# A change to a kernel

A Trainium2 kernel in raw Bass. Each change is traced through the code before it is run; then its result is given, and at the end why.

## The inputs

From the reference program:

~~~python
kernel_name = 'mk_gnn_ffn_d2_gnn_r16_5e4a3f'
~~~

The reference program's inputs, by name, type and shape:

~~~text
x: float32 [3125, 256]
src: int32 [53125]
dst: int32 [53125]
L0_gnn_Wl0: float32 [256, 512]
L0_gnn_bl0: float32 [512]
L0_gnn_Wr0: float32 [256, 512]
L0_gnn_gamma0: float32 [512]
L0_gnn_beta0: float32 [512]
L0_gnn_Wl1: float32 [512, 512]
L0_gnn_bl1: float32 [512]
L0_gnn_Wr1: float32 [512, 512]
L0_gnn_gamma1: float32 [512]
L0_gnn_beta1: float32 [512]
L0_gnn_Wl2: float32 [512, 256]
L0_gnn_bl2: float32 [256]
L0_gnn_Wr2: float32 [512, 256]
L0_gnn_gamma2: float32 [256]
L0_gnn_beta2: float32 [256]
L0_ffn_W_fx: float32 [256, 512]
L0_ffn_b_fx: float32 [512]
L0_ffn_W_x: float32 [256, 512]
L0_ffn_b_x: float32 [512]
L0_ffn_W_slice: float32 [64, 64]
L0_ffn_b_slice: float32 [64]
L0_ffn_W_q: float32 [64, 64]
L0_ffn_W_k: float32 [64, 64]
L0_ffn_W_v: float32 [64, 64]
L0_ffn_W_out: float32 [512, 256]
L0_ffn_b_out: float32 [256]
L0_ffn_temperature: float32 [1, 8, 1, 1]
L1_gnn_W1: float32 [256, 256]
L1_gnn_b1: float32 [256]
L1_gnn_W2: float32 [256, 256]
L1_gnn_b2: float32 [256]
L1_gnn_a: float32 [1]
L1_ffn_Wr: float32 [256, 8]
L1_ffn_br: float32 [8]
L1_ffn_ln_g: float32 [8, 256]
L1_ffn_ln_b: float32 [8, 256]
L1_ffn_W1: float32 [8, 256, 1024]
L1_ffn_b1: float32 [8, 1024]
L1_ffn_W2: float32 [8, 1024, 256]
L1_ffn_b2: float32 [8, 256]
~~~

## The kernel

This version passes the check below. Parts that the changes do not touch are left out, as marked.

~~~python
import concourse.bass as bass
from concourse import mybir
from contextlib import ExitStack, contextmanager
P = 128
N = 3125
EDGES = 53125
F = 256
HID = 512
T = -(-N // P)
TAIL = N - (T - 1) * P
BT = 5
NB = T // BT
BC = BT * P
HB = BC // 2
# ... lines 15 to 21 left out
EPS = 1e-5
# ... lines 23 to 25 left out
EXPERTS, EH = 8, 1024
# ... lines 27 to 33 left out
ALU, ACT, AX = mybir.AluOpType, mybir.ActivationFunctionType, mybir.AxisListType
class Order:
    def __init__(self, eng, sem):
        self.eng, self.sem, self.base, self.n, self.turn, self.per = eng, sem, 0, 0, None, 0
    def mark(self, ins):
        ins.then_inc(self.sem, 1)
        self.n += 1
    def settle(self):
        if self.turn is None:
            self.eng.wait_ge(self.sem, self.base + self.n)
        else:
            self.eng.wait_ge(self.sem, self.turn * self.per + (self.base + self.n))
    @contextmanager
    def loop(self, count, per):
        self.base, self.n = self.base + self.n, 0
        with self.eng.Fori(0, count) as i:
            self.turn, self.per = i, per
            yield i
            assert self.n == per, (self.n, per)
        self.base, self.n, self.turn = self.base + count * per, 0, None
    @contextmanager
    def loop_from(self, first, end, per):
        self.base, self.n = self.base + self.n - first * per, 0
        with self.eng.Fori(first, end) as i:
            self.turn, self.per = i, per
            yield i
            assert self.n == per, (self.n, per)
        self.base, self.n, self.turn = self.base + end * per, 0, None
def build(nc, x, src, dst, w, out):
    ctx = ExitStack()
    with ctx:
# ... lines 65 to 70 left out
        def runs(ap, **k):
            return ap.rearrange("p (a b) -> p a b", **k)
# ... lines 73 to 81 left out
        harena = sb("harena", [P, 12864])
        tarena = sb("tarena", [P, 4 * T * P])
        xrows = sb("xrows", [P, T, F])
        wl = sb("wl", [P, 2048])
        wr = sb("wr", [P, 2048])
        feat = sb("feat", [P, 4, BC])
        late = sb("late", [P, T * P])
        wxs = sb("wxs", [P, 2, HID])
        ident = sb("ident", [P, P])
        ident16 = sb("ident16", [P, P], fp16)
        ones = sb("ones", [P, P])
        ones16 = sb("ones16", [P, P], fp16)
        tri = sb("tri", [P, P])
        ln_st = sb("ln_st", [P, T, 6])
        ln_mv = sb("ln_mv", [P, T, 2])
        ln_r = sb("ln_r", [P, T])
        ln_s = sb("ln_s", [P, T])
# ... lines 99 to 103 left out
        amax = sb("amax", [P, T])
        sc = sb("sc", [P, 4])
        sc1 = sb("sc1", [1, 4])
        slice_bias = sb("slice_bias", [1, HID])
        chunk = [ring[:, :].bitcast(fp16)[:, q * BT * BC:(q + 1) * BT * BC].rearrange("p (s c) -> p s c", s=BT)
# ... lines 109 to 116 left out
        ps = ctx.enter_context(nc.psum_tensor("ps", [P, 8, 512], fp32))
# ... lines 118 to 146 left out
        urow = feat[:, 2:4, :].rearrange("p a b -> p (a b)").rearrange("p (t c) -> p t c", c=F)
# ... lines 148 to 159 left out
        hrec = harena[:, 11824:11824 + 3 * HEADS].rearrange("p (s h) -> p s h", s=3)
        bout = harena[:, 9472:9472 + F]
        bias_rep = harena[:, 11848:11848 + HID]
        weight_sum = late[:, 2600:2600 + HID]
        zero_row = harena[0:1, 9728:9728 + HID]
        wout = wl[0:DH, :].rearrange("p (h o) -> p h o", h=HEADS)
        wfx = wr[:, 0:1024].rearrange("p (d c) -> p d c", d=2)
        wconv = [wr[:, 1024 + k * 512:1536 + k * 512].rearrange("p (d c) -> p d c", d=2) for k in range(2)]
        bconv = [late[:, k * F:(k + 1) * F] for k in range(2)]
# ... lines 169 to 175 stand in the diff
            conv_halves.append((runs(h16[:, c0:c0 + T * (F + 2)], a=T), runs(h16[:, c0 + T * (F + 2):c0 + T * (2 * F + 2)], a=T)))
        wsquare = late[:, 530:532]
        wnorm = late[:, 532:534]
        wroute = late[:, 600:600 + 2 * EXPERTS].rearrange("p (d e) -> p d e", d=2)
        broute = late[0:1, 616:616 + EXPERTS]
        evec_in = late[0:96, 640:640 + P]
        evec = late[:, 768:768 + 96]
        xn = runs(tarena[:, T * F:2 * T * F], a=T)
        got = [runs(tarena[:, k * T * F:(k + 1) * T * F], a=T) for k in range(2)]
        w1e = [ring[:, s * 4096:s * 4096 + 2048].rearrange("p (d h) -> p d h", d=2) for s in range(2)]
        w2e = [ring[:, s * 4096 + 2048:(s + 1) * 4096].rearrange("p (k o) -> p k o", k=EK) for s in range(2)]
        hT = [harena[:, s * 2048:(s + 1) * 2048].rearrange("p (k n) -> p k n", k=EK) for s in range(2)]
        xin = [runs(harena[:, 4096 + s * CT * F:4096 + (s + 1) * CT * F], a=CT) for s in range(2)]
        xeT = [runs(harena[:, 5120 + s * 2 * CAP:5120 + (s + 1) * 2 * CAP], a=2) for s in range(2)]
        yrow = [runs(harena[:, 6144 + s * CT * F:6144 + (s + 1) * CT * F], a=CT) for s in range(2)]
# ... lines 191 to 198 stand in the diff
        trash_i = harena[:, 9920:9921].bitcast(i32)
        rank, total, ends, starts = (harena[:, 9928 + k * EXPERTS:9928 + (k + 1) * EXPERTS] for k in range(4))
        chunks_i = harena[:, 9960:9960 + EXPERTS].bitcast(i32)
        chunk_no_i = harena[0:1, 9968:9968 + CHUNKS].bitcast(i32)
        chunk_no, chunk_of = harena[0:1, 10000:10000 + CHUNKS], harena[0:1, 10032:10032 + CHUNKS]
        passed = harena[0:1, 10064:10064 + CHUNKS * EXPERTS].rearrange("p (c e) -> p c e", c=CHUNKS)
        consts_ready, filled, edges_in, x_in, zero_ready, zeroed, vec_in = map(sem, (
            "consts_ready", "filled", "edges_in", "x_in", "zero_ready", "zeroed", "vec_in"))
        fold_in, fold_pe, fold_dve = map(sem, ("fold_in", "fold_pe", "fold_dve"))
# ... lines 208 to 210 left out
        chunk_in = [sem(f"chunk_in{q}") for q in range(NB)]
        chunk_used = [sem(f"chunk_used{q}") for q in range(NB)]
        wr_in, wl_in, wr1_in, wl1_in, w2_in = map(sem, ("wr_in", "wl_in", "wr1_in", "wl1_in", "w2_in"))
        dve_order, pool_order = sem("dve_order"), sem("pool_order")
        ln_var, ln_std, bn_done = map(sem, ("ln_var", "ln_std", "bn_done"))
# ... lines 216 to 222 left out
        deg, degdone = fresh("agg0", "deg", "degdone")
# ... lines 224 to 228 left out
        c_ones, c_square, c_norm, c_sum, c_deg, c_hi, c_read, c_h, c_x = fresh(
            "conv", "ones", "squares", "norms", "squares_summed", "degrees", "hi", "sums_read", "hidden", "x")
        r_rows, r_tps, r_tcp, r_lg, r_lgc = fresh("route", "rows", "transposed", "copied", "logits", "logits_copied")
        r_dve, r_pe, r_act, r_trash = fresh("route", "dve", "pe", "act", "trash")
        e_vec_out, tok_zeroed, e_xn, tok_sorted = fresh("expert", "vectors_stored", "rows_zeroed", "rows", "rows_sorted")
# ... lines 234 to 267 left out
        def before(i):
            return 2 if i >= 1 else 1
        DIMS = [(2, 4), (4, 4), (4, 2)]
        PASSES = [1, 2, 1]
        FIRST = [0, NB, 3 * NB, 4 * NB]
        @block.sync
        def _(sp):
# ... lines 275 to 280 left out
            sp.dma_start(xrows[:, 0:T - 1, :], x[0:(T - 1) * P, :].rearrange("(t p) d -> p t d", p=P)).then_inc(x_in, 16)
            sp.dma_start(xrows[0:TAIL, T - 1, :], x[(T - 1) * P:N, :]).then_inc(x_in, 16)
# ... lines 283 to 295 left out
            with sp.Fori(0, NG // LOOK - 1) as i:
                for s in range(LOOK):
                    sp.wait_ge(compared, LOOK * i + (s + 1))
                    sp.dma_start(krow[:, s, :], key_rows[bass.ds(i * (LOOK * GE) + (s + LOOK) * GE, GE)].partition_broadcast(P)).then_inc(krow_in[s], 16)
            sp.wait_ge(scattered, NG * GQ * 16)
            def load_chunks(table, b, done):
                for q in range(NB):
                    sp.wait_ge(chunk_used[q], done)
                    sp.dma_start(chunk_flat[q], table[:, bass.ds(b, 1), q * BT * BC:(q + 1) * BT * BC].rearrange("p o e -> p (o e)")).then_inc(chunk_in[q], 16)
# ... lines 305 to 313 left out
            for q in range(NB):
                sp.wait_ge(chunk_used[q], FIRST[3] + 4 * NB + 1)
            sp.wait_ge(r_act, 2)
            for k0, k1, c0 in ((0, EK, 0), (EK, EK + 2, 64), (EK + 2, EV, 80)):
                sp.dma_start(evec_rows[:, :, k0:k1].rearrange("e p k -> p e k"),
                             evec[:, c0:c0 + EXPERTS * (k1 - k0)].rearrange("p (e k) -> p e k", e=EXPERTS), allow_slow_non_contiguous=True).then_inc(e_vec_out, 16)
            sp.wait_ge(e_vec_out, 16 * 3)
            sp.wait_ge(r_dve, 3)
            def load_rows(c, s):
# ... lines 323 to 327 left out
                sp.dma_start(xin[s], tok_in[bass.ds(c * CAP, CAP), :].rearrange("(i p) d -> p i d", p=P)).then_inc(e_in[s], 16)
# ... lines 329 to 332 left out
            def store_chunk(c, s):
                sp.dma_start(tok_out[bass.ds(c * CAP, CAP), :].rearrange("(i p) d -> p i d", p=P), yrow[s]).then_inc(y_out[s], 16)
# ... lines 335 to 358 left out
        def _(pool):
# ... lines 360 to 425 left out
            rows, tps = conv[0:2]
# ... lines 427 to 449 left out
        def _(act):
            def wait(s, value):
                act.wait_ge(s, value)
                if not isinstance(value, int):
                    act.nop(nofuse=True)
# ... lines 455 to 471 left out
            def ln_sqrt(k):
                wait(ln_var, k)
                nc.scalar.activation(ln_s[:, :], ln_r[:, :], ACT.Sqrt).then_inc(ln_std, 1)
            def bn_sqrt(k, n):
                wait(ln_var, k)
                nc.scalar.activation(bn_k[:, 1, 0:n], bn_k[:, 0, 0:n], ACT.Sqrt).then_inc(ln_std, 1)
            def products_done(l, b, fo, nfo):
                _, _, _, _, _, rps, rdone = ent[l]
                wait(rps, b * nfo + (fo + 2))
# ... lines 481 to 484 left out
            wait(vec_in, 16 * 9)
            wait(zeroed, 16 * (NB + 1))
            wait(tok_zeroed, 16 * 3)
            wait(fold_dve, 5)
            rows, hi, lo, tps, tcopied, rps, rdone = ent[0]
            hh, _ = halves(F)
            with act.Fori(0, NB) as b:
                for i in range(BT):
                    wait(rows, b * BT + (i + 1))
                    nc.scalar.activation(hh[:, bass.ds(b * BT + i, 1), :], urow[:, i:i + 1, :], ACT.Copy, scale=LN_SCALE).then_inc(hi, 1)
                wait(tps, b + 2)
                wait(rps, b * 4 + 1)
                nc.scalar.activation(feat[:, 0:2, :], ps[:, 0:4, :].rearrange("p (f k) c -> p f (k c)", f=2)[:, :, 0:BC], ACT.Copy).then_inc(tcopied, 1)
                for fo in range(4):
                    products_done(0, b, fo, 4)
            with act.Fori(0, NB) as b:
                for q in range(NB):
                    store, s = astore[q % 2], q % 2
                    wait(ad_out[s], b * (16 * (3 - s)) + 16 * (q // 2 + 1))
                    for i in range(BT):
                        n = q * BT + i
                        wait(ad_ps, b * (NB * BT) + (n + 1))
                        nc.scalar.activation(store[:, i, :], ps16[:, 6 + n % 2, 0:BC], ACT.Copy).then_inc(ad_sb, 1)
                    wait(ad_sb, b * (NB * BT) + ((q + 1) * BT + 1))
                    act.dma_start(ad[:, q, bass.ds(b * (BT * BC), BT * BC)], store.rearrange("p i c -> p (i c)")).then_inc(ad_out[s], 16)
            bn_sqrt(2, 4)
            for l in (1, 2):
                rows, hi, lo, tps, tcopied, rps, rdone = ent[l]
                nfo = DIMS[l][1]
                hh, _ = halves(HID)
                wait(bn_done, l)
                if l == 1:
                    wait(sc_ready, 1)
                with act.Fori(0, NB) as b:
                    wait(tps, b * BT + 1)
                    wait(rps, b * nfo + 1)
                    for f in range(4):
                        nc.scalar.activation(feat[:, f, :], tfeat[:, f, nodes(b)], ACT.Relu,
                                             bias=bn_k[:, 3, f:f + 1], scale=bn_k[:, 0, f:f + 1]).then_inc(rows, 1)
                    for i in range(BT):
                        wait(tps, b * BT + (i + 2))
                        t = bass.ds(b * BT + i, 1)
                        if l == 1:
                            nc.scalar.activation(hh[:, t, :], ps[:, i % 4:i % 4 + 1, :], ACT.Copy, scale=sc[:, 0:1]).then_inc(hi, 1)
# ... lines 529 to 532 left out
                if l == 2:
                    hh, _ = halves(F)
                    wait(sc_ready, 2)
                    with act.Fori(0, T) as t:
                        nc.scalar.activation(hh[:, bass.ds(t, 1), :], stage_rows[:, bass.ds(t, 1), :], ACT.Copy, scale=sc[:, 0:1]).then_inc(tcopied, 1)
                bn_sqrt(2 + l, nfo)
            rows, lo, tps = ent[3]
            wait(bn_done, 3)
            with act.Fori(0, NB) as b:
                wait(tps, b * BT + 1)
                for f in range(2):
                    nc.scalar.activation(feat[:, f, :], tfeat[:, f, nodes(b)], ACT.Relu,
                                         bias=bn_k[:, 3, f:f + 1], scale=bn_k[:, 0, f:f + 1]).then_inc(rows, 1)
# ... lines 546 to 550 left out
            def transposed_copy(b, i, tps, tcp, bank, columns, base=0):
                wait(tps, b * BT + (base + BT + i + 1))
                nc.scalar.activation(columns, ps[:, bank, 0:F].rearrange("p (f c) -> p f c", f=2), ACT.Copy).then_inc(tcp, 1)
            def f_copy(t, i):
                wait(f_tps, t + 1)
                nc.scalar.activation(feat[:, 0:2, i * P:(i + 1) * P], ps[:, 7, 0:F].rearrange("p (f c) -> p f c", f=2), ACT.Copy).then_inc(f_tcp, 1)
            def f_exps(t, i):
                wait(f_sub, t + 2)
                nc.scalar.activation(logit[:, i % 3, :], logit[:, i % 3, :], ACT.Exp).then_inc(f_exp, 1)
            def f_weights(t, i):
                wait(f_used, t + (BT + 1))
                nc.scalar.activation(tfeat[:, :, bass.ds(t * P, P)], ps[:, 2 + i % 2, :].rearrange("p (k c) -> p k c", k=4), ACT.Copy).then_inc(f_swc, 1)
            three_stages(act.Fori(1, NB), f_copy, f_exps, f_weights)
            wait(f_dve, 6)
            nc.scalar.activation(att, att, ACT.Exp, scale=DH ** -0.5).then_inc(f_act, 1)
            wait(f_swc, T + 2)
            with act.Fori(0, NB) as b:
                for i in range(BT):
                    wait(f_rps, b * BT + (i + 1))
                    nc.scalar.activation(feat[:, :, i * P:(i + 1) * P], tfeat[:, :, bass.ds(b * BC + i * P, P)], ACT.Copy).then_inc(f_slot, 1)
            ln_sqrt(6)
            wait(c_sum, 1)
            nc.scalar.activation(wnorm, ps[:, 7, 200:202], ACT.Sqrt, scale=float(F)).then_inc(c_norm, 1)
            def conv_rows(k):
                _, tps, tcp, xps, hi, _ = conv
                def copy(t, i):
                    wait(tps, t + (k * T + BT + 1))
                    nc.scalar.activation(feat[:, 0:2, i * P:(i + 1) * P], ps[:, i % 2, 0:F].rearrange("p (f c) -> p f c", f=2), ACT.Copy).then_inc(tcp, 1)
                def high(t, i):
                    wait(xps, t + (k * T + 1))
                    nc.scalar.activation(conv_halves[0][0][:, bass.ds(t, 1), 0:F], ps[:, 2 + i % 2, 0:F].unsqueeze(1), ACT.Copy, scale=sc[:, 0:1]).then_inc(hi, 1)
                wait(sc_ready, 3 + k)
                three_stages(act.Fori(1, NB), copy, high, nothing)
            for c in range(4):
                if c == 0:
                    wait(c_ones, 2)
                if c % 2 == 0:
                    conv_rows(c // 2)
                    with act.Fori(0, NB) as b:
                        wait(c_deg, b + (c // 2 * NB + 1))
# ... lines 591 to 601 stand in the diff
            nc.scalar.activation(evec, ps[:, 6, 0:96], ACT.Copy).then_inc(r_act, 1)
            with act.Fori(0, CHUNKS // 2) as g:
                for s in range(2):
                    for k in range(EK):
                        wait(e_hps, g * (2 * EK) + (s * EK + k + 1))
                        nc.scalar.activation(hT[s][:, k, :], ps[:, k % 4, 0:CAP], ACT.Gelu, bias=evc[s][:, k:k + 1]).then_inc(e_gelu, 1)
        @block.vector
        def _(dve):
            o = Order(dve, dve_order)
            V = nc.vector
# ... lines 612 to 617 left out
            def step(ins):
                o.mark(ins)
                o.settle()
# ... lines 621 to 640 left out
            V.reciprocal(rtemp[0:1, :], temp_row).then_inc(fold_dve, 1)
            dve.wait_ge(fold_pe, 1)
            V.tensor_copy(wxT.rearrange("p h d -> p (h d)"), ps[0:DH, 1:5, :].rearrange("p k c -> p (k c)")).then_inc(fold_dve, 1)
            dve.wait_ge(fold_pe, 2)
            V.tensor_copy(rtemp, ps[:, 7, 0:HEADS]).then_inc(fold_dve, 1)
            dve.wait_ge(fold_pe, 3)
            dve.wait_ge(fold_dve, 3)
            o.mark(V.tensor_tensor(bias_raw.rearrange("p (h g) -> p h g", h=HEADS), ps[0:1, 7, :].rearrange("p (h g) -> p h g", h=HEADS),
                                   bsl_row.unsqueeze(1).to_broadcast([1, HEADS, G]), ALU.add))
            for d in range(2):
                V.tensor_tensor(wxs[:, d, :].rearrange("p (h g) -> p h g", h=HEADS), ps[:, 5 + d, :].rearrange("p (h g) -> p h g", h=HEADS),
                                rtemp.unsqueeze(2).to_broadcast([P, HEADS, G]), ALU.mult).then_inc(fold_dve, 1)
# ... lines 653 to 672 stand in the diff
                return V.tensor_scalar(dst_ap, rows[:, bass.ds(t, 1), :].rearrange("p o c -> p (o c)"), ln_mv[:, bass.ds(t, 1), 0], ln_r[:, bass.ds(t, 1)],
                                       ALU.subtract, ALU.mult)
            def half_scale(k, cols):
                V.tensor_reduce(sc[:, 2:3], amax[:, 0:cols], AX.X, ALU.max).then_inc(sc_col, 1)
                dve.wait_ge(sc_row, k)
                step(V.tensor_reduce(sc1[:, 0:1], ps[0:1, 7, 0:P], AX.X, ALU.max))
                step(V.tensor_scalar(sc1[:, 1:2], sc1[:, 0:1], 1e-30, None, ALU.max))
                V.tensor_scalar(sc1[:, 2:3].bitcast(i32), sc1[:, 1:2].bitcast(i32), 0x7F800000, None, ALU.bitwise_and).then_inc(sc_pow, 1)
                dve.wait_ge(sc_all, k)
                step(V.tensor_scalar(sc[:, 1:2], ps[:, 7, P:P + 1], 2.0 ** -13, None, ALU.mult))
                V.reciprocal(sc[:, 0:1], sc[:, 1:2]).then_inc(sc_ready, 1)
# ... lines 684 to 703 left out
            rows, hi, lo, tps, tcopied, rps, rdone = ent[0]
            hh, hl = halves(F)
            with o.loop_from(1, NB + 1, 2 * LOOK) as i:
# ... lines 707 to 709 left out
                for k in range(BT):
                    normalized(urow[:, k, :], i * BT + (k - BT)).then_inc(rows, 1)
                edges_of(i, False)
                for k in range(BT):
                    dve.wait_ge(hi, i * BT + (k + 2 - BT))
                    t = bass.ds(i * BT + (k - BT), 1)
                    V.scalar_tensor_tensor(out=hl[:, t, :], in0=urow[:, k:k + 1, :], scalar=LN_SCALE, in1=hh[:, t, :],
                                           op0=ALU.mult, op1=ALU.subtract).then_inc(lo, 1)
            with o.loop_from(NB + 1, NG // LOOK, 2 * LOOK) as i:
                edges_of(i, False)
            for l in range(3):
                nfi, nfo = DIMS[l]
                np_ = PASSES[l]
                mean, ops, odone = agg[l]
# ... lines 724 to 726 left out
                def aggregated(b, width):
                    if l == 0:
                        dve.wait_ge(deg, b + 1)
# ... lines 730 to 732 left out
                        V.reciprocal(deginv[:, nodes(b)], deginv[:, nodes(b)]).then_inc(degdone, 1)
# ... lines 734 to 736 left out
                    for k in range(np_):
                        dve.wait_ge(chunk_used[NB - 1], b * np_ + (FIRST[l] + k + 2))
                        for j in range(2):
                            V.scalar_tensor_tensor(out=two(feat[:, 2 * k + j, :]), in0=ps[:, 2 * j:2 * j + 2, 0:HB], scalar=inv,
                                                   in1=two(deginv[:, nodes(b)]), op0=ALU.mult, op1=ALU.mult).then_inc(mean, 1)
                    for fo in range(nfo):
                        if l < 2:
                            dve.wait_ge(ops, b * nfo + (fo + 2))
                            k = 4 + 2 * (fo % 2)
                            V.tensor_tensor(two(tfeat[:, fo, nodes(b)]), ps[:, k:k + 2, 0:HB], two(tfeat[:, fo, nodes(b)]), ALU.add).then_inc(odone, 1)
                        else:
                            dve.wait_ge(mean, b * 2 + (fo + 3))
                            V.tensor_tensor(tfeat[:, fo, nodes(b)], feat[:, fo, :], tfeat[:, fo, nodes(b)], ALU.add).then_inc(odone, 1)
# ... lines 750 to 762 left out
                V.tensor_scalar(bn_k[:, 0, 0:nfo], bn_mv[:, 0:nfo, 1], EPS, None, ALU.add).then_inc(ln_var, 1)
                dve.wait_ge(ln_std, 2 + l)
# ... lines 765 to 767 left out
                V.tensor_tensor(bn_k[:, 3, 0:nfo], vec[l][:, 2, 0:nfo], bn_k[:, 1, 0:nfo], ALU.subtract).then_inc(bn_done, 1)
                if l == 0:
# ... lines 770 to 774 left out
                    rows, hi, lo, tps, tcopied, rps, rdone = ent[1]
                    hh, hl = halves(HID)
# ... lines 777 to 779 left out
                    with dve.Fori(0, NB) as b:
                        for i in range(BT):
                            dve.wait_ge(hi, b * BT + (i + 2))
                            t = bass.ds(b * BT + i, 1)
                            V.scalar_tensor_tensor(out=hl[:, t, :], in0=ps[:, i % 4:i % 4 + 1, :], scalar=sc[:, 0:1], in1=hh[:, t, :],
                                                   op0=ALU.mult, op1=ALU.subtract).then_inc(lo, 1)
                elif l == 1:
                    rows, hi, lo, tps, tcopied, rps, rdone = ent[2]
                    with dve.Fori(0, NB) as b:
                        for i in range(BT):
                            dve.wait_ge(hi, b * BT + (i + 2))
                            V.tensor_reduce(amax[:, bass.ds(b * BT + i, 1)], ps[:, i % 4, 0:F], AX.X, ALU.max,
                                            apply_absolute_value=True).then_inc(lo, 1)
                    dve.wait_ge(lo, T + 1)
                    half_scale(2, T)
                    hh, hl = halves(F)
                    dve.wait_ge(sc_ready, 2)
                    with dve.Fori(0, T) as t:
                        dve.wait_ge(tcopied, t + 2)
                        V.scalar_tensor_tensor(out=hl[:, bass.ds(t, 1), :], in0=stage_rows[:, bass.ds(t, 1), :], scalar=sc[:, 0:1],
                                               in1=hh[:, bass.ds(t, 1), :], op0=ALU.mult, op1=ALU.subtract).then_inc(lo, 1)
                else:
                    rows, lo, tps = ent[3]
                    with dve.Fori(0, NB) as b:
                        for i in range(BT):
                            dve.wait_ge(tps, b * BT + (i + 2))
                            t = bass.ds(b * BT + i, 1)
                            V.tensor_tensor(xrows[:, t, :], ps[:, i % 4:i % 4 + 1, 0:F], xrows[:, t, :], ALU.add).then_inc(lo, 1)
# ... lines 808 to 810 left out
            dve.sem_inc(c_read, BT)
            dve.sem_inc(conv[5], 1)
            dve.sem_inc(r_lgc, 1)
            dve.sem_inc(e_y, 2)
            dve.wait_ge(ent[3][1], T + 1)
            dve.wait_ge(chunk_used[NB - 1], FIRST[3] + 1)
            V.memset(zero_row, 0.0).then_inc(f_zero, 1)
            layernorm_stats(5)
            def f_normal(t, i):
                dve.wait_ge(f_used, t + 1)
                normalized(urow[:, i, :], t).then_inc(f_rows, 1)
            def f_shift(t, i):
# ... lines 823 to 826 left out
                V.tensor_tensor(logit[:, s, :].rearrange(H8, h=HEADS), logit[:, s, :].rearrange(H8, h=HEADS),
                                hmax[:, s, :].unsqueeze(2).to_broadcast([P, HEADS, G]), ALU.subtract).then_inc(f_sub, 1)
# ... lines 829 to 846 left out
            V.reciprocal(rnorm, rnorm).then_inc(f_dve, 1)
# ... lines 848 to 857 left out
            V.tensor_tensor(a4, lg4, hmax[0:DH, 0, :].unsqueeze(2).to_broadcast([DH, HEADS, G]), ALU.subtract).then_inc(f_dve, 1)
# ... lines 859 to 871 left out
            with dve.Fori(0, NB) as b:
                for i in range(BT):
                    dve.wait_ge(f_rps, b * BT + (BT + i + 1))
                    t = bass.ds(b * BT + i, 1)
                    V.tensor_tensor(xrows[:, t, :], ps[:, i % 4:i % 4 + 1, 0:F], xrows[:, t, :], ALU.add).then_inc(f_x, 1)
            dve.wait_ge(f_x, T + 1)
            layernorm_stats(6)
            for hh, _ in conv_halves:
                V.memset(hh[:, :, F:F + 2], 1.0).then_inc(c_ones, 1)
# ... lines 881 to 886 left out
            step(V.tensor_copy(amax[:, 0:1], wnorm[:, 0:1]))
            half_scale(3, 1)
            def conv_normal(t, i):
                dve.wait_ge(conv[1], t + 1)
                normalized(urow[:, i, :], t).then_inc(conv[0], 1)
            def conv_low(k):
                hh, hl = conv_halves[0]
                def low(t, i):
                    dve.wait_ge(conv[4], t + (k * T + 1))
# ... lines 896 to 901 stand in the diff
                if c == 2:
                    o.settle()
                    step(V.tensor_scalar(amax[:, :], amax[:, :], wnorm[:, 1:2], None, ALU.mult))
# ... lines 905 to 911 stand in the diff
                    if c % 2 == 0:
                        dve.nop(nofuse=True)
                        V.reciprocal(rdeg, rdeg).then_inc(c_deg, 1)
                        dve.wait_ge(c_deg, b + (c // 2 * NB + 1))
                    else:
                        step(V.reciprocal(rdeg, rdeg))
                    if c % 2 == 0:
                        hh, hl = conv_halves[1]
                        for i in range(BT):
                            dve.wait_ge(c_hi, b * BT + (c // 2 * T + i + 1))
                            t = bass.ds(b * BT + i, 1)
# ... lines 923 to 962 stand in the diff
                return ap.unsqueeze(2).to_broadcast([P, T, EXPERTS])
            for top, sel in ((top1, sel1), (top2, sel2)):
                step(V.tensor_reduce(top, lgt, AX.X, ALU.max))
                step(V.tensor_tensor(pri, lgt, each(top), ALU.is_equal))
                step(V.tensor_tensor(pri, pri, rank.unsqueeze(1).to_broadcast([P, T, EXPERTS]), ALU.mult))
                step(V.tensor_reduce(first, pri, AX.X, ALU.max))
                step(V.tensor_tensor(sel, pri, each(first), ALU.is_equal))
                if sel is sel1:
                    step(V.scalar_tensor_tensor(out=lgt, in0=sel, scalar=-3e38, in1=lgt, op0=ALU.mult, op1=ALU.add))
            V.tensor_tensor(gate2, top2, top1, ALU.subtract).then_inc(r_dve, 1)
# ... lines 973 to 979 left out
            V.tensor_tensor(picked, sel1, sel2, ALU.add).then_inc(r_dve, 1)
# ... lines 981 to 1004 left out
            V.tensor_scalar(ids, chunk_of, float(EXPERTS - 1), None, ALU.min).then_inc(r_dve, 1)
# ... lines 1006 to 1045 left out
        def _(pe):
            M = nc.tensor.matmul
# ... lines 1048 to 1066 left out
            M(ps[:, 7, 0:HEADS], ones[0:1, :], rtemp[0:1, :], start=True, stop=True).then_inc(fold_pe, 1)
# ... lines 1068 to 1084 left out
            rows, hi, lo, tps, tcopied, rps, rdone = ent[0]
            pe.wait_ge(wr_in, 16)
            pe.wait_ge(fold_dve, 5)
            with pe.Fori(0, NB) as b:
                pe.wait_ge(rows, b * BT + BT)
# ... lines 1090 to 1097 left out
            def aggregate(l, b, k, width, at_rows=None):
                n = b * PASSES[l] + (FIRST[l] + k)
                hh, hl = halves(width)
                if l == 0:
                    pe.wait_ge(agg[0][2], b * 4 + 1)
                for q in range(NB):
                    pe.wait_ge(chunk_in[q], n * 16 + 16)
                    order = [(s, f) for s in range(BT) for f in range(2)]
                    for s, f in (sorted(order, key=lambda sf: sf[1]) if q == 0 else order):
                        t = q * BT + s
                        if l == 0 and f == 0:
                            pe.wait_ge(ad_sb, b * (NB * BT) + (t if t >= 2 else 1))
                            for j in range(BT):
                                ins = nc.tensor.transpose(ps16[:, 6 + t % 2, j * P:(j + 1) * P], chunk[q][:, j, s * P:(s + 1) * P], ident16[:, :])
# ... lines 1112 to 1121 stand in the diff
                            for h in range(2):
                                ins = M(ps[:, 2 * f + h, 0:HB], part[:, t, (2 * k + f) * P:(2 * k + f + 1) * P], chunk[q][:, s, h * HB:(h + 1) * HB],
                                        start=(t == 0 and part is hh), stop=(t == T - 1 and part is hl))
                    ins.then_inc(chunk_used[q], 1)
            def mean_products(l, b, nfi, nfo):
                mean, ops, odone = agg[l]
                pe.wait_ge(mean, (b + 1) * (2 * PASSES[l]) + 2)
                if l == 0:
                    pe.wait_ge(degdone, b + 2)
                    pe.wait_ge(ad_sb, (b + 1) * (NB * BT) + 1)
# ... lines 1132 to 1139 left out
            def half_scale(k):
                pe.wait_ge(sc_col, k)
                M(ps[0:1, 7, 0:P], sc[:, 2:3], ident[:, :], start=True, stop=True).then_inc(sc_row, 1)
                pe.wait_ge(sc_pow, k)
                M(ps[:, 7, P:P + 1], ones[0:1, :], sc1[:, 2:3], start=True, stop=True).then_inc(sc_all, 1)
# ... lines 1145 to 1153 left out
            rows, hi, lo, tps, tcopied, rps, rdone = ent[1]
            pe.wait_ge(wr1_in, 16)
            pe.wait_ge(sc_ready, 1)
            with pe.Fori(0, NB) as b:
                pe.wait_ge(rows, b * 4 + 4)
# ... lines 1159 to 1171 left out
            rows, hi, lo, tps, tcopied, rps, rdone = ent[2]
            pe.wait_ge(w2_in, 32)
            pe.wait_ge(agg[1][2], NB * 4 + 1)
            with pe.Fori(0, NB) as b:
                pe.wait_ge(rows, b * 4 + 4)
# ... lines 1177 to 1187 left out
            rows, lo, tps = ent[3]
            pe.wait_ge(agg[2][0], NB * 2 + 2)
            with pe.Fori(0, NB) as b:
                pe.wait_ge(rows, b * 2 + 2)
# ... lines 1192 to 1199 left out
            pe.sem_inc(r_tps, BT)
# ... lines 1201 to 1205 left out
            M(ps[:, 0, :], ones[0:1, :], slice_bias[:, :], start=True, stop=True).then_inc(f_lg, 1)
# ... lines 1207 to 1212 left out
            def f_logits(t, i):
                pe.wait_ge(f_tcp, t + 2)
                pe.wait_ge(f_sub, t + (2 - before(i)))
# ... lines 1216 to 1218 left out
            def f_tokens(t, i):
                pe.wait_ge(f_sw, t + 1)
                pe.wait_ge(f_swc, t + (3 - before(i)))
# ... lines 1222 to 1230 left out
            M(ps[0:DH, 6, :], ones[:, 0:DH], weight_sum, start=True, stop=True).then_inc(f_pe, 1)
# ... lines 1232 to 1272 left out
            def turned(b, i, rows, tps, tcp, base=0):
                pe.wait_ge(rows, b * BT + (base + i + 1))
                pe.wait_ge(tcp, b * BT + (base + max(i - 1, 0) + 1))
                for f in range(2):
                    ins = nc.tensor.transpose(ps[:, i % 2, f * P:(f + 1) * P], urow[:, i, f * P:(f + 1) * P], ident[:, :])
                ins.then_inc(tps, 1)
            def conv_rows(k):
                rows, tps, tcp, xps, _, lo = conv
                def turn(t, i):
                    pe.wait_ge(rows, t + (k * T + 1))
                    pe.wait_ge(tcp, t + (k * T + 2 - before(i)))
                    for f in range(2):
                        ins = nc.tensor.transpose(ps[:, i % 2, f * P:(f + 1) * P], urow[:, i, f * P:(f + 1) * P], ident[:, :])
                    ins.then_inc(tps, 1)
                def product(t, i):
                    pe.wait_ge(tcp, t + (k * T + 2))
                    pe.wait_ge(lo, t + (k * T + 2 - before(i)))
                    for d in range(2):
                        ins = M(ps[:, 2 + i % 2, 0:F], feat[:, d, i * P:(i + 1) * P], wconv[k][:, d, :], start=(d == 0), stop=(d == 1))
                    ins.then_inc(xps, 1)
                three_stages(pe.Fori(1, NB), turn, product, nothing)
# ... lines 1294 to 1330 stand in the diff
            M(ps[:, 4, 0:T * EXPERTS], tri[:, :], flat, start=True, stop=True)
            M(ps[:, 5, 0:T * EXPERTS], ones[:, :], flat, start=True, stop=True).then_inc(r_pe, 1)
            pe.wait_ge(r_dve, 5)
            pe.wait_ge(r_act, 2)
            def turn_rows(c, s):
                pe.wait_ge(e_in[s], c)
                for i in range(CT):
                    for d in range(2):
                        ins = nc.tensor.transpose(ps[:, 6 + s, d * CAP + i * P:d * CAP + (i + 1) * P], xin[s][:, i, d * P:(d + 1) * P], ident[:, :])
# ... lines 1340 to 1387 left out
~~~

## The check

Each version is built for the chip and then run in the instruction-level simulator with its race detector on. The run must end, and the outputs must be finite and agree with the reference within bounds. A version can fail by a data race, a semaphore race, a deadlock, NaN or inf, wrong values, a read of memory that it has not written, or a refusal by the build. The simulator fills memory that was never written with NaN and refuses most reads of bytes that still belong to an earlier tile. The race detector takes semaphore waits and drains, with what follows from them, as order. Queue order serves between TensorE's matmuls and transposes, except in the row-tile case below; on another engine it does not order a compute instruction's write after an earlier compute instruction's read, whatever the distance. It also counts as data races, when nothing orders them, two engines on one PSUM bank and 32-partition quadrant, reads included; two matmuls from different row tiles of one tiling mode into one bank and quadrant; and two Pool instructions in which different Q7 cores both read or both write the same 16 partitions, the cores being counted from each operand's start partition. A wait on an engine's compute instruction covers its earlier compute instructions. Most reads of SBUF or PSUM bytes last written under another tensor's name are refused, padding included.

## Change 1, to the kernel above

~~~diff
--- before.py
+++ after.py
@@ -169,7 +169,7 @@
         slope = late[:, 512:513]
         rdeg = late[:, 520:520 + BT]
         rows2 = tarena[:, 0:T * F].rearrange("p (t c) -> p t c", t=T)
-        zrows, negrows, urows = (runs(tarena[:, (T + k * BT) * F:(T + (k + 1) * BT) * F], a=BT) for k in range(3))
+        zrows, negrows, urows = (runs(harena[:, k * BT * F:(k + 1) * BT * F], a=BT) for k in range(3))
         conv_halves = []
         for k in range(2):
             c0 = k * T * (2 * F + 2)
@@ -191,8 +191,9 @@
         b2e = [harena[:, 7168 + s * F:7168 + (s + 1) * F] for s in range(2)]
         evc = [harena[:, 7680 + s * EV:7680 + (s + 1) * EV] for s in range(2)]
         ids = harena[0:1, 7712:7712 + CHUNKS].bitcast(i32)
-        lgt, pri, sel1, sel2, picked, count, place, seg_start = (
-            harena[:, 8000 + k * T * EXPERTS:8000 + (k + 1) * T * EXPERTS].rearrange("p (t e) -> p t e", t=T) for k in range(8))
+        lgt = late[:, 1540:1540 + T * EXPERTS].rearrange("p (t e) -> p t e", t=T)
+        pri, sel1, sel2, picked, count, place, seg_start = (
+            harena[:, 8000 + k * T * EXPERTS:8000 + (k + 1) * T * EXPERTS].rearrange("p (t e) -> p t e", t=T) for k in range(7))
         top1, top2, gate1, gate2, first, trash = (harena[:, 9600 + k * T:9600 + (k + 1) * T] for k in range(6))
         slot_at, slot_in, slot_out = (harena[:, 9760 + k * 2 * T:9760 + (k + 1) * 2 * T].rearrange("p (k t) -> p k t", k=2) for k in range(3))
         slot_in, slot_out = slot_in.bitcast(i32), slot_out.bitcast(i32)
@@ -591,11 +592,13 @@
                         for i in range(BT):
                             nc.scalar.activation(conv_halves[1][0][:, bass.ds(b * BT + i, 1), 0:F], ps[:, i, 0:F].unsqueeze(1),
                                                  ACT.Copy, scale=rdeg[:, i:i + 1]).then_inc(c_hi, 1)
-            ln_sqrt(7)
             with act.Fori(0, NB) as b:
-                for i in range(BT):
-                    transposed_copy(b, i, r_tps, r_tcp, i % 2, feat[:, 0:2, i * P:(i + 1) * P])
-            ln_sqrt(8)
+                blk = bass.ds(b * BT, BT)
+                for k in range(2):
+                    wait(ln_var, b * 2 + (7 + k))
+                    nc.scalar.activation(ln_s[:, blk], ln_r[:, blk], ACT.Sqrt).then_inc(ln_std, 1)
+                for i in range(BT):
+                    transposed_copy(b, i, r_tps, r_tcp, 5 + i % 2, feat[:, 0:2, i * P:(i + 1) * P])
             wait(r_dve, 1)
             nc.scalar.activation(gate2, gate2, ACT.Exp).then_inc(r_act, 1)
             wait(r_pe, 1)
@@ -653,20 +656,22 @@
             o.settle()
             o.mark(V.tensor_tensor(slice_bias[:, :].rearrange("p (h g) -> p h g", h=HEADS), bias_raw.rearrange("p (h g) -> p h g", h=HEADS),
                                    rtemp[0:1, :].unsqueeze(2).to_broadcast([1, HEADS, G]), ALU.mult))
+            def norm_variance(tiles):
+                st = [ln_st[:, tiles, j] for j in range(6)]
+                mean, var = ln_mv[:, tiles, 0], ln_mv[:, tiles, 1]
+                o.mark(V.tensor_tensor(mean, st[1], st[4], ALU.add))
+                o.mark(V.tensor_tensor(ln_r[:, tiles], st[1], st[4], ALU.subtract))
+                o.mark(V.tensor_tensor(var, st[2], st[5], ALU.add))
+                o.settle()
+                o.mark(V.tensor_scalar(mean, mean, 0.5, None, ALU.mult))
+                step(V.scalar_tensor_tensor(out=ln_s[:, tiles], in0=ln_r[:, tiles], scalar=0.25, in1=ln_r[:, tiles], op0=ALU.mult, op1=ALU.mult))
+                step(V.scalar_tensor_tensor(out=var, in0=var, scalar=1.0 / F, in1=ln_s[:, tiles], op0=ALU.mult, op1=ALU.add))
+                V.tensor_scalar(ln_r[:, tiles], var, EPS, None, ALU.add).then_inc(ln_var, 1)
             def layernorm_stats(k, rows=xrows):
                 with o.loop(T, 1) as t:
                     o.mark(V.bn_stats(ln_st[:, bass.ds(t, 1), :].rearrange("p o s -> p (o s)"), rows[:, bass.ds(t, 1), :].rearrange("p o c -> p (o c)")))
                 o.settle()
-                st = [ln_st[:, :, j] for j in range(6)]
-                mean, var = ln_mv[:, :, 0], ln_mv[:, :, 1]
-                o.mark(V.tensor_tensor(mean, st[1], st[4], ALU.add))
-                o.mark(V.tensor_tensor(ln_r[:, :], st[1], st[4], ALU.subtract))
-                o.mark(V.tensor_tensor(var, st[2], st[5], ALU.add))
-                o.settle()
-                o.mark(V.tensor_scalar(mean, mean, 0.5, None, ALU.mult))
-                step(V.scalar_tensor_tensor(out=ln_s[:, :], in0=ln_r[:, :], scalar=0.25, in1=ln_r[:, :], op0=ALU.mult, op1=ALU.mult))
-                step(V.scalar_tensor_tensor(out=var, in0=var, scalar=1.0 / F, in1=ln_s[:, :], op0=ALU.mult, op1=ALU.add))
-                V.tensor_scalar(ln_r[:, :], var, EPS, None, ALU.add).then_inc(ln_var, 1)
+                norm_variance(slice(0, T))
                 dve.wait_ge(ln_std, k)
                 step(V.reciprocal(ln_r[:, :], ln_s[:, :]))
             def normalized(dst_ap, t, rows=xrows):
@@ -896,6 +901,12 @@
                     V.scalar_tensor_tensor(out=hl[:, bass.ds(t, 1), :], in0=ps[:, 2 + i % 2, 0:F].unsqueeze(1), scalar=sc[:, 0:1],
                                            in1=hh[:, bass.ds(t, 1), 0:F], op0=ALU.mult, op1=ALU.subtract).then_inc(conv[5], 1)
                 return low
+            def edge_means(b, c):
+                step(V.tensor_scalar(rdeg, rdeg, sc[:, 1:2], None, ALU.mult))
+                for i in range(BT):
+                    V.scalar_tensor_tensor(out=zrows[:, i, :], in0=ps[:, i, 0:F], scalar=rdeg[:, i:i + 1], in1=bconv[c // 2],
+                                           op0=ALU.mult, op1=ALU.add).then_inc(c_read, 1)
+                dve.wait_ge(c_read, b * BT + (c * T + 2 * BT))
             dve.wait_ge(sc_ready, 3)
             three_stages(dve.Fori(1, NB), conv_normal, nothing, conv_low(0))
             for c in range(4):
@@ -905,7 +916,9 @@
                     half_scale(4, T)
                     dve.wait_ge(sc_ready, 4)
                     three_stages(dve.Fori(1, NB), nothing, nothing, conv_low(1))
-                with o.loop(NB, {0: 1, 1: 5, 2: 1, 3: 11}[c]) as b:
+                if c == 3:
+                    break
+                with o.loop(NB, (1, 5, 1)[c]) as b:
                     blk = bass.ds(b * BT, BT)
                     dve.wait_ge(chunk_used[NB - 1], b + (FIRST[3] + c * NB + 2))
                     step(V.tensor_scalar(rdeg, ps[:, 0:BT, F], 1.0, None, ALU.max))
@@ -923,40 +936,56 @@
                             V.scalar_tensor_tensor(out=hl[:, t, :], in0=ps[:, i, 0:F].unsqueeze(1), scalar=rdeg[:, i:i + 1], in1=hh[:, t, 0:F],
                                                    op0=ALU.mult, op1=ALU.subtract).then_inc(c_read, 1)
                     else:
-                        step(V.tensor_scalar(rdeg, rdeg, sc[:, 1:2], None, ALU.mult))
-                        for i in range(BT):
-                            V.scalar_tensor_tensor(out=zrows[:, i, :], in0=ps[:, i, 0:F], scalar=rdeg[:, i:i + 1], in1=bconv[c // 2],
-                                                   op0=ALU.mult, op1=ALU.add).then_inc(c_read, 1)
-                        dve.wait_ge(c_read, b * BT + (c * T + 2 * BT))
-                        if c == 3:
-                            for i in range(BT):
-                                o.mark(normalized(urows[:, i, :], b * BT + i))
-                            o.settle()
-                            step(V.tensor_tensor(zrows, zrows, urows, ALU.add))
+                        edge_means(b, c)
                         step(V.tensor_scalar(negrows, zrows, 0.0, slope, ALU.min, ALU.mult))
-                        if c == 1:
-                            V.scalar_tensor_tensor(out=rows2[:, blk, :], in0=zrows, scalar=0.0, in1=negrows, op0=ALU.max, op1=ALU.add).then_inc(c_h, 1)
-                            dve.wait_ge(c_h, b + 1)
-                            o.mark(V.tensor_reduce(amax[:, blk], rows2[:, blk, :], AX.X, ALU.max, apply_absolute_value=True))
-                        else:
-                            step(V.scalar_tensor_tensor(out=zrows, in0=zrows, scalar=0.0, in1=negrows, op0=ALU.max, op1=ALU.add))
-                            V.tensor_tensor(xrows[:, blk, :], xrows[:, blk, :], zrows, ALU.add).then_inc(c_x, 1)
+                        V.scalar_tensor_tensor(out=rows2[:, blk, :], in0=zrows, scalar=0.0, in1=negrows, op0=ALU.max, op1=ALU.add).then_inc(c_h, 1)
+                        dve.wait_ge(c_h, b + 1)
+                        o.mark(V.tensor_reduce(amax[:, blk], rows2[:, blk, :], AX.X, ALU.max, apply_absolute_value=True))
+            def block_norm(b, rows, k):
+                blk = bass.ds(b * BT, BT)
+                dve.nop(nofuse=True)
+                for i in range(BT):
+                    t = bass.ds(b * BT + i, 1)
+                    o.mark(V.bn_stats(ln_st[:, t, :].rearrange("p o s -> p (o s)"), rows[:, t, :].rearrange("p o c -> p (o c)")))
+                o.settle()
+                norm_variance(blk)
+                dve.wait_ge(ln_std, b * 2 + (7 + k))
+                dve.nop(nofuse=True)
+                step(V.reciprocal(ln_r[:, blk], ln_s[:, blk]))
+            def router_logits(t0, n):
+                dve.wait_ge(r_lg, n)
+                V.tensor_copy(lgt[:, bass.ds(t0, BT), :], ps[:, 7, 0:BT * EXPERTS].rearrange("p (t e) -> p t e", t=BT)).then_inc(r_lgc, 1)
+            def output_block(b):
+                blk = bass.ds(b * BT, BT)
+                dve.wait_ge(chunk_used[NB - 1], b + (FIRST[3] + 3 * NB + 2))
+                step(V.tensor_scalar(rdeg, ps[:, 0:BT, F], 1.0, None, ALU.max))
+                step(V.reciprocal(rdeg, rdeg))
+                edge_means(b, 3)
+                for i in range(BT):
+                    o.mark(normalized(urows[:, i, :], b * BT + i))
+                o.settle()
+                step(V.tensor_tensor(zrows, zrows, urows, ALU.add))
+                step(V.tensor_scalar(negrows, zrows, 0.0, slope, ALU.min, ALU.mult))
+                step(V.scalar_tensor_tensor(out=zrows, in0=zrows, scalar=0.0, in1=negrows, op0=ALU.max, op1=ALU.add))
+                V.tensor_tensor(xrows[:, blk, :], xrows[:, blk, :], zrows, ALU.add).then_inc(c_x, 1)
+                dve.wait_ge(c_x, b + 1)
+                block_norm(b, xrows, 0)
+                for i in range(BT):
+                    dve.wait_ge(r_tps, b * BT + (i + 1))
+                    normalized(urow[:, i, :], b * BT + i).then_inc(r_rows, 1)
+                    o.mark(normalized(rows2[:, bass.ds(b * BT + i, 1), :].rearrange("p o c -> p (o c)"), b * BT + i))
+                o.settle()
+                block_norm(b, rows2, 1)
+                for i in range(BT):
+                    normalized(xn[:, bass.ds(b * BT + i, 1), :].rearrange("p o c -> p (o c)"), b * BT + i, rows2).then_inc(e_xn, 1)
+            o.settle()
+            output_block(0)
+            with o.loop_from(1, NB, 40) as b:
+                output_block(b)
+                router_logits(b * BT - BT, b)
+            router_logits(T - BT, NB)
+            dve.wait_ge(r_lgc, NB + 1)
             dve.wait_ge(c_x, NB)
-            layernorm_stats(7)
-            with o.loop(NB, BT) as b:
-                for i in range(BT + 2):
-                    if i < BT:
-                        dve.wait_ge(r_tps, b * BT + (i + 1))
-                        normalized(urow[:, i, :], b * BT + i).then_inc(r_rows, 1)
-                        o.mark(normalized(rows2[:, bass.ds(b * BT + i, 1), :].rearrange("p o c -> p (o c)"), b * BT + i))
-                    if i >= 2:
-                        dve.wait_ge(r_lg, b * BT + (i - 1))
-                        V.tensor_copy(lgt[:, bass.ds(b * BT + i - 2, 1), :].rearrange("p o e -> p (o e)"), ps[:, 2 + i % 2, 0:EXPERTS]).then_inc(r_lgc, 1)
-            o.settle()
-            layernorm_stats(8, rows2)
-            with dve.Fori(0, T) as t:
-                normalized(xn[:, bass.ds(t, 1), :].rearrange("p o c -> p (o c)"), t, rows2).then_inc(e_xn, 1)
-            dve.wait_ge(r_lgc, T + 1)
             for e in range(EXPERTS):
                 o.mark(V.memset(rank[:, e:e + 1], float(EXPERTS - e)))
             def each(ap):
@@ -1112,10 +1141,13 @@
                             ins.then_inc(ad_ps, 1)
                             if t == 0:
                                 pe.wait_ge(degdone, b + 1)
-                            for h in range(2):
-                                ins = M(ps[:, 4 + h, 0:HB], ones16[:, :], chunk[q][:, s, h * HB:(h + 1) * HB], start=(t == 0), stop=(t == T - 1))
-                            if t == T - 1:
-                                ins.then_inc(deg, 1)
+                            if s == 0:
+                                for j in range(BT):
+                                    for h in range(2):
+                                        ins = M(ps[:, 4 + h, 0:HB], ones16[:, :], chunk[q][:, j, h * HB:(h + 1) * HB],
+                                                start=(t + j == 0), stop=(t + j == T - 1))
+                                if q == NB - 1:
+                                    ins.then_inc(deg, 1)
                         if t == 0:
                             pe.wait_ge(agg[l][0], b * (2 * PASSES[l]) + (2 * k + f + 1))
                         for part in (hh, hl):
@@ -1294,37 +1326,51 @@
             pe.wait_ge(f_x, T + 1)
             pe.wait_ge(c_square, 2)
             M(ps[:, 7, 200:202], ones[:, :], wsquare, start=True, stop=True).then_inc(c_sum, 1)
+            def conv_sums(b, c):
+                hh, hl = conv_halves[c % 2]
+                for q in range(NB):
+                    pe.wait_ge(chunk_in[q], b * 16 + 16 * (FIRST[3] + c * NB + 1))
+                    order = [(s, i) for s in range(BT) for i in range(BT)]
+                    for s, i in (sorted(order, key=lambda si: si[1]) if q == 0 else order):
+                        t = q * BT + s
+                        if t == 0:
+                            pe.wait_ge(c_read, b * BT + (c * T + i + 1))
+                        lhs = chunk[q][:, s, i * P:(i + 1) * P]
+                        M(ps[:, i, 0:F + 1], lhs, hh[:, t, 0:F + 1], start=(t == 0), stop=False)
+                        ins = M(ps[:, i, 0:F], lhs, hl[:, t, :], start=False, stop=(t == T - 1))
+                    ins.then_inc(chunk_used[q], 1)
             for c in range(4):
-                hh, hl = conv_halves[c % 2]
                 if c % 2 == 0:
                     half_scale(3 + c // 2)
                     conv_rows(c // 2)
                     pe.wait_ge(conv[5], (c // 2 + 1) * T + 1)
-                with pe.Fori(0, NB) as b:
-                    for q in range(NB):
-                        pe.wait_ge(chunk_in[q], b * 16 + 16 * (FIRST[3] + c * NB + 1))
-                        order = [(s, i) for s in range(BT) for i in range(BT)]
-                        for s, i in (sorted(order, key=lambda si: si[1]) if q == 0 else order):
-                            t = q * BT + s
-                            if t == 0:
-                                pe.wait_ge(c_read, b * BT + (c * T + i + 1))
-                            lhs = chunk[q][:, s, i * P:(i + 1) * P]
-                            M(ps[:, i, 0:F + 1], lhs, hh[:, t, 0:F + 1], start=(t == 0), stop=False)
-                            ins = M(ps[:, i, 0:F], lhs, hl[:, t, :], start=False, stop=(t == T - 1))
-                        ins.then_inc(chunk_used[q], 1)
+                if c < 3:
+                    with pe.Fori(0, NB) as b:
+                        conv_sums(b, c)
             pe.wait_ge(moe_w, 16 * 5)
-            pe.wait_ge(c_read, 4 * T + BT)
-            with pe.Fori(0, NB) as b:
+            def route(t0, n):
                 for i in range(BT + 1):
                     if i < BT:
-                        turned(b, i, r_rows, r_tps, r_tcp)
+                        pe.wait_ge(r_rows, t0 + (i + 1))
+                        pe.wait_ge(r_tcp, t0 + (i + 2 - before(i)))
+                        for f in range(2):
+                            ins = nc.tensor.transpose(ps[:, 5 + i % 2, f * P:(f + 1) * P], urow[:, i, f * P:(f + 1) * P], ident[:, :])
+                        ins.then_inc(r_tps, 1)
                     if i >= 1:
                         j = i - 1
-                        pe.wait_ge(r_tcp, b * BT + (j + 2))
-                        pe.wait_ge(r_lgc, b * BT + (max(j - 1, 0) + 1))
+                        pe.wait_ge(r_tcp, t0 + (j + 2))
+                        if j == 0:
+                            pe.wait_ge(r_lgc, n)
+                        logits = ps[:, 7, j * EXPERTS:(j + 1) * EXPERTS]
                         for d in range(2):
-                            M(ps[:, 2 + j % 2, 0:EXPERTS], feat[:, d, j * P:(j + 1) * P], wroute[:, d, :], start=(d == 0), stop=False)
-                        M(ps[:, 2 + j % 2, 0:EXPERTS], ones[0:1, :], broute, start=False, stop=True).then_inc(r_lg, 1)
+                            M(logits, feat[:, d, j * P:(j + 1) * P], wroute[:, d, :], start=(d == 0), stop=False)
+                        ins = M(logits, ones[0:1, :], broute, start=False, stop=True)
+                ins.then_inc(r_lg, 1)
+            conv_sums(0, 3)
+            with pe.Fori(1, NB) as b:
+                conv_sums(b, 3)
+                route(b * BT - BT, b)
+            route(T - BT, NB)
             nc.tensor.transpose(ps[:, 6, 0:96], evec_in, ident[0:96, 0:96]).then_inc(r_pe, 1)
             pe.wait_ge(r_dve, 2)
             flat = picked.rearrange("p t e -> p (t e)")
~~~

### Trace

1. Hunks, in order.
   - `zrows, negrows, urows` move from `tarena` columns above `rows2` to `harena[:, 0:3840]`.
   - `lgt` moves to `late[:, 1540:1740]`. The other seven router arrays shift down within `harena` from 8000.
   - ACT: two whole-array square roots become two per block, on `ln_var`/`ln_std`. The router copies read banks 5 and 6.
   - `norm_variance(tiles)` is factored out of `layernorm_stats`.
   - `edge_means` is factored out. The c == 3 body becomes `output_block`, with `block_norm` and `router_logits`, under `o.loop_from(1, NB, 40)`.
   - PE degrees: the `ones16` products are grouped per chunk at s == 0, banks 4 and 5, semaphore `deg`.
   - PE: `conv_sums` is factored out. `route` uses banks 5, 6 and 7, one block behind c == 3.

2. Degree grouping. At q = 0, s = 0, f = 0 the j loop uses t + j = 0..4, with start only at 0. At q = 4 it uses 20..24, with stop at 24, and `ins.then_inc(deg, 1)` sits on the last product. `pe.wait_ge(degdone, b + 1)` still precedes the first write. The other sums use banks 0 to 3 and the transposes banks 6 and 7. Every chunk is still waited on through `chunk_in[q]`, and its five products come before `chunk_used`. Same 25 addends, same banks: closed.

3. Order counts. `output_block` marks two steps for `rdeg`, one in `edge_means` (3), five `normalized` (8) and three steps (11). The first `block_norm` adds 5 + 6 + 1 = 12 (23), the five `rows2` rows make 28, and the second `block_norm` makes 40. This equals `per`. At b = 1 the settle value is 40 + (base + n0 − 40) + n, which continues block 0. The c == 1 loop keeps 1 + 1 + 1 + 1 + 1 = 5. Closed.

4. Does the `ln_std` handshake hold? After `layernorm_stats(6)` both counts are 6. Block 0 raises `ln_var` to 7 and 8, block 4 to 15 and 16. ACT waits `b * 2 + (7 + k)` with the same numbers. In the second norm, `ln_r` is rewritten after `o.settle()`, whose last mark is a `normalized` issued after every `r_rows` one, so their reads are covered. Closed.

5. Could the pipelined router lock or race? PE order is sums 0, sums 1, route 0, sums 2, and so on. `output_block(1)` needs `chunk_used` of sums 1 and then `r_tps` ≥ 6..10. `pe.sem_inc(r_tps, BT)` supplies 5 and route 0 the rest, and route 0 needs nothing from DVE later than block 0. `router_logits(b * BT - BT, b)` waits `r_lg` ≥ b, raised once per route; PE waits `r_lgc` ≥ n, which starts at 1. Banks 0 to 4 (sums), 5 and 6 (transposes) and 7 (logits) are disjoint. ACT rewrites `feat[:, 0:2, ...]` only after the next block's `r_tps`, which follows the earlier logits products on PE. No cycle is visible.

6. Who else owns `harena[:, 0:3840]`? `conv_halves` are slices of `h16` at `c0 = k * T * (2 * F + 2)`, so k = 0 covers fp16 elements 0..12849 and k = 1 covers 12850..25699. The definition of `h16` is left out. The sizes identify it: 25700 fp16 elements need 12850 fp32 columns; `harena` has 12864, `tarena` has 12800, and `ring` holds the chunks in use. So half 0 lies in `harena` columns 0..6424 and half 1 in 6425..12849.

7. Is half 0 live when zrows is written? c = 1 and c = 3 sum over `conv_halves[1]`, since `c % 2` is 1. Half 0's data from c = 0 is spent by c = 1, and `conv_rows(1)` refills it for c = 2. For ordering, `chunk_used[NB - 1]` at c = 1 follows all c = 0 matmuls, and ACT's refill waits for `sc_ready` ≥ 4, after DVE's last c = 1 block. No race appears, and the hidden-row columns are rewritten.

8. Is all of half 0 rewritten before c = 2? `hh` in half 0 has F + 2 = 258 fp16 columns per tile. Columns F and F + 1 hold ones, set once, before c = 0, by `V.memset(hh[:, :, F:F + 2], 1.0).then_inc(c_ones, 1)`. The refill writes `conv_halves[0][0][:, bass.ds(t, 1), 0:F]` on ACT, and the low half on DVE goes to `hl`. Neither touches columns 256 and 257. The printed c == 2 path has `o.settle()`, the `amax` step, `half_scale(4, T)` and `three_stages(...)`, with no memset of ones.

9. Which bytes are hit? Tile t's ones pair is the fp32 word 129·t + 128. The c = 1 writes to `zrows` cover words 0..1279, so t = 0..8 (word 1160 for t = 8; t = 9 is 1289). `negrows` covers 1280..2559, so t = 9..18 (word 2450 for t = 18). `urows` is not written until c = 3. So 19 of the 25 tiles lose their ones on all 128 partitions, at c = 1, b = 0, and again on each later trip. They are left holding block 4's values.

10. What does c = 2 read there? `M(ps[:, i, 0:F + 1], lhs, hh[:, t, 0:F + 1], ...)` includes column F = 256, the low 16 bits of each overwritten fp32 word. Word 128·(t + 1) + t falls inside the rows of `zrows`, whose values come from `ps * rdeg + bconv`: full fp32 mantissas with effectively arbitrary low bits. An fp16 pattern with its five exponent bits all set is Inf or NaN, about one pattern in 32. Nine tiles × 128 partitions give 1152 such words from `zrows` alone, so about 36 are expected to be Inf or NaN; `negrows` adds more where its values are negative.

11. How far does it spread? The matmul contracts over all source partitions, and a zero adjacency entry times Inf or NaN is NaN. So `ps[:, i, F]` becomes NaN for every destination, not only for neighbours. Then `step(V.tensor_scalar(rdeg, ps[:, 0:BT, F], 1.0, None, ALU.max))` and the reciprocal feed the c = 2 scaling into `conv_halves[1]`, which c = 3 sums into `xrows`. Whether `max` with 1.0 keeps a NaN is not stated by the Trainium skill. If it kept 1.0 instead, the degrees would be wrong but finite.

12. Remaining place: at c = 3 `zrows`, `negrows` and `urows` overwrite half 0 after its last use in c = 2. `lgt` in `late` keeps off half 1 while PE reads it; the left-out lines could place something else in `late[:, 1540:1740]`, but no printed view does.

13. Weighing. Semaphores, banks and counts close. The certain fault is the loss of the ones columns of half 0 at c = 1, met when c = 2 forms its degrees. It happens on every schedule. NaN in the degree column, carried into the second convolution, is the likeliest first symptom; finite wrong degrees come second, if the clamp discards NaN. The forecast is NaN or Inf.

Verdict before the run: it produces NaN or inf (chance of passing: 4 in 100).

### Result

The version produced NaN or inf.

~~~text
NonfiniteError: harena has 6 nan elements, 0.018239299610894943%
~~~

## Why change 1 failed

Another version passed the same check. Against the failing version:

~~~diff
--- before.py
+++ after.py
@@ -169,7 +169,8 @@
         slope = late[:, 512:513]
         rdeg = late[:, 520:520 + BT]
         rows2 = tarena[:, 0:T * F].rearrange("p (t c) -> p t c", t=T)
-        zrows, negrows, urows = (runs(harena[:, k * BT * F:(k + 1) * BT * F], a=BT) for k in range(3))
+        zrows, negrows = (runs(harena[:, T * (F + 2) // 2 + k * BT * F:T * (F + 2) // 2 + (k + 1) * BT * F], a=BT) for k in range(2))
+        urows = runs(harena[:, 0:BT * F], a=BT)
         conv_halves = []
         for k in range(2):
             c0 = k * T * (2 * F + 2)
~~~

The count names the read. 6 / 0.00018239 = 32896 = 128 × 257, the shape of `hh[:, t, 0:F + 1]` in the sums' first matmul. The message gives `harena`, so half 0 lies there; which tile it was is not printed.

Columns 256 and 257 of each `hh` tile hold ones, set once by `V.memset(hh[:, :, F:F + 2], 1.0)`. The change puts `zrows` and `negrows` at `harena[:, 0:2560]`. At c = 1 every block writes them. The ones pair of tile t is fp32 word 129·t + 128, so tiles 0 to 18 lose theirs.

Before c = 2 the refill writes only `0:F` of `hh`, plus `hl`. Column 256 is therefore read as the low half of an fp32 value, and some of those patterns are fp16 NaN: likely the 6 reported.

The deciding rule comes from the code: the ones are written once and every c = 2 tile reads them. In the kernel before the change, the three views lay in `tarena`, above `rows2`.

The repair starts `zrows` and `negrows` at `T * (F + 2) // 2` = 3225, ending before 5785, inside half 0's `hl` (3225 to 6424), which `conv_low(1)` rewrites whole. `urows` moves from column 2560 to column 0, over ones pairs, but is written only at c = 3, after c = 2's sums. That is a cure. By the code a chip would read the same overwritten ones; not run.

The trace in hindsight. The forecast was right. Steps 8 and 9 decided it: the refill stops at `0:F`, and word 129·t + 128 falls inside `zrows` and `negrows` for 19 tiles (t = 18 gives 2450, t = 19 gives 2579, past 2559).

Step 13 is false in part: "NaN in the degree column" as "the likeliest first symptom". The message names `harena`, the matmul's operand, before any sum in `ps`.

Step 6 rested on the left-out definition of `h16`, inferred from sizes; the message settles it. Step 11's doubt about `max` with NaN was never reached and stays open. The counts 40, 5 and 1152 / 32 = 36 recompute.

To carry over. When scratch views move into a buffer thought spent, list the columns that its refill does not rewrite, such as constants set once, and check whether a later pass still reads them.
